# A change to a kernel

A Trainium2 kernel in raw Bass. Each change is traced through the code before it is run; then its result is given, and at the end why.

## The inputs

From the reference program:

~~~python
kernel_name = 'mk_sandwich_d2_jaxref_r8_55eb37'
~~~

The reference program's inputs, by name, type and shape:

~~~text
L0_attn_x: float32 [2, 1024, 256]
L0_attn_wq: float32 [256, 256]
L0_attn_wk: float32 [256, 64]
L0_attn_wv: float32 [256, 64]
L0_attn_wo: float32 [256, 256]
L0_ffn_W_fc: float32 [1024, 256]
L0_ffn_W_proj: float32 [256, 1024]
L1_attn_W_in: float32 [256, 1216]
L1_attn_W_out: float32 [512, 256]
L1_attn_dt_bias: float32 [64]
L1_attn_A_log: float32 [64]
L1_attn_D_param: float32 [64]
L1_attn_B_bias: float32 [64, 64]
L1_attn_C_bias: float32 [64, 64]
L1_attn_rope_freqs: float32 [64, 32]
L1_attn_norm_w: float32 [512]
L1_ffn_factors: float32 [8, 256, 256]
L1_ffn_bias: float32 [256]
~~~

## The kernel

This version passes the check below. Parts that the changes do not touch are left out, as marked.

~~~python
from contextlib import ExitStack
import numpy as np
import concourse.bass as bass
from concourse import mybir
F32 = mybir.dt.float32
BF16 = mybir.dt.bfloat16
ALU = mybir.AluOpType
ACT = mybir.ActivationFunctionType
AX = mybir.AxisListType.X
P = 128
BLOCKS = 4
ARENA = 43392
C = 256
KC = C // P
EPS_LN = 1e-5
H0, G0, D0, WIN = 16, 4, 16, 32
# ... lines 17 to 23 stand in the diff
HID, GROUP = 1024, 64
HK = HID // P
HEADS, HD, NS = 64, 8, 64
DI = HEADS * HD
ROT = NS // 2
EPS_SS = 1e-6
Q = 64
# ... lines 31 to 35 left out
def attention_plan(NT):
    def pieces(i):
        n = i + 1
        if n <= 4:
            nh = 4 // n
            return [(h, nh, 0, n) for h in range(0, H0, nh)]
        nh = 4 // (n - 4)
        return [p for h in range(0, H0, nh) for p in [(q, 1, 0, 4) for q in range(h, h + nh)] + [(h, nh, 4, n - 4)]]
# ... lines 44 to 78 left out
        self.region, self.used = region, 0
# ... lines 80 to 91 left out
def build(nc, x, wq, wk, wv, wo, w_fc, w_proj, w_in, w_out, dt_bias, a_log, d_param, b_bias, c_bias, freqs, norm_w,
          factors, bias, ident_d, cos_d, sin_d, masks_d, reset_d, pick_d, spread_d, steps_d, heads_d, out):
    NB, T, _ = x.shape
    NT = T // P
# ... lines 96 to 99 left out
    with ctx:
        def sb(name, shape, dt=F32):
            return ctx.enter_context(nc.sbuf_tensor(name, shape, dt))
        def sem(name):
            return ctx.enter_context(nc.semaphore(name))
        PS = ctx.enter_context(nc.psum_tensor("PS", [P, 8, 512], F32))
        def psb(bank, n=1):
            return PS[:, bank, :].bitcast(BF16)
        ident = sb("ident", [P, P])
        nident = sb("nident", [P, P])
        identb = sb("identb", [P, P], BF16)
        cosq = sb("cosq", [P, NT, D0])
        sinq = sb("sinq", [P, NT, D0])
        masks = sb("masks", [P, 2 * P + H0 * WIN], BF16)
        maskq, maskk, maskl = masks[:, 0:P], masks[:, P:2 * P], masks[:, 2 * P:]
        wqkv = sb("wqkv", [P, KC, 384])
        wo_s = sb("wo_s", [P, KC, C])
        w_in_s = sb("w_in_s", [P, KC, 2 * DI + 3 * NS])
        w_out_s = sb("w_out_s", [P, DI // P, C])
        nw_s = sb("nw_s", [P, DI // P])
        fsum = sb("fsum", [P, KC, C])
# ... lines 121 to 130 left out
        XT = sb("XT", [P, KC, T])
# ... lines 132 to 140 left out
        sbl = sb
        arena = Arena(region)
        def sb(name, shape, dt=F32):
            return arena.take(*shape[1:], dt=dt, parts=shape[0])
        QT = sb("QT", [SPLIT + 3, H0, T], BF16)
        KT = sb("KT", [SPLIT + 3, G0, T], BF16)
# ... lines 147 to 159 stand in the diff
        MX = sb("MX", [P, 3, H0], BF16)
        MS = sb("MS", [3 * H0, P], BF16)
        ML = sb("ML", [P, H0])
        PL = sb("PL", [P, H0 * WIN])
        PLE = sb("PLE", [P, H0 * WIN])
        PLT = sb("PLT", [P, H0 * WIN])
# ... lines 166 to 168 left out
        RG = sb("RG", [P, 2, H0])
# ... lines 170 to 172 left out
        ATT = sb("ATT", [P, KC, P])
        attention_used = arena.used
        arena = Arena(region)
# ... lines 176 to 178 left out
        YF = arena.take(KC, 512)
        w1T = arena.take(KC, HID)
        w2T = arena.take(HK, C)
        fac = arena.take(KC, RANK, C)
        w1T_d = nc.dram_tensor("w1T_scratch", (P, KC * HID), F32, kind="Internal").ap()
        w2T_d = nc.dram_tensor("w2T_scratch", (P, HK * C), F32, kind="Internal").ap()
        onesc = sbl("onesc", [P, 1])
        touch = sbl("touch", [P, 1])
        gs = sbl("gs", [P, NT])
        arena = Arena(region)
        arena.used = spare_at
# ... lines 190 to 193 left out
        assert arena.used <= attention_used
        arena.used = attention_used
        XF = arena.take(NT, C)
        arena.used = attention_used
        TW = arena.take(2, 2048)
# ... lines 199 to 204 left out
        ternary_used = arena.used
        setup_used = attention_used + 4096
        arena = Arena(region)
# ... lines 208 to 218 left out
        arena.used = shared + 4 * T
# ... lines 220 to 225 left out
        arena.used = shared + 10 * T
# ... lines 227 to 234 left out
        arena.used = shared
# ... lines 236 to 247 left out
        arena.used = max(arena.used, setup_used, prep_used)
# ... lines 249 to 251 left out
        assert ternary_used <= arena.used, (ternary_used, arena.used)
# ... lines 253 to 255 left out
        small_at = arena.used
# ... lines 257 to 260 left out
        loop_used = arena.used
        arena.used = small_at
        masks_f = arena.take(2 * P + H0 * WIN)
# ... lines 264 to 269 left out
        assert arena.used <= small_at + PAIRS * P // 2, arena.used - small_at
        arena.used = shared
# ... lines 272 to 277 left out
        s_w = sem("weights_loaded")
        s_wt = sem("ff_weights_staged")
        s_wb = sem("bf16_identity_ready")
        s_one = sem("constants_set")
        s_x = sem("x_loaded")
        s_va = sem("variance_ready")
        s_rt = sem("root_ready")
        s_xn = sem("xn_ready")
# ... lines 286 to 296 stand in the diff
        s_smu = sem("max_scores_used")
        s_sl = sem("local_scores_ready")
        s_slu = sem("local_scores_used")
        s_ple = sem("local_probs_ready")
        s_plt = sem("local_probs_transposed")
        s_ol = sem("local_out_ready")
# ... lines 303 to 407 left out
        NLOAD = 13
# ... lines 409 to 411 left out
        def at(b, n, back=0):
# ... lines 413 to 416 left out
        def _(sp):
            row = lambda v, n: v.rearrange("(o n) -> o n", o=1).to_broadcast([P, n])
# ... lines 419 to 426 left out
            ):
                sp.dma_start(dst, src, allow_slow_non_contiguous=True).then_inc(s_first, 16)
# ... lines 429 to 439 left out
            ):
                sp.dma_start(dst, src, allow_slow_non_contiguous=True).then_inc(s_w, 16)
            sp.dma_start(TW[:, 0].rearrange("p (k n) -> p k n", k=HK), w_fc.rearrange("(k p) n -> p k n", p=P)).then_inc(s_wt, 16)
            sp.dma_start(TW[:, 1].rearrange("p (k n) -> p k n", k=KC), w_proj.rearrange("(k p) n -> p k n", p=P)).then_inc(s_wt, 16)
            def loop_constants():
                sp.wait_ge(s_fe, 1)
                sp.dma_start(turns_d, FE).then_inc(s_fes, 16)
                sp.wait_ge(s_qxt, NT)
# ... lines 448 to 457 left out
            for b in range(NB):
                for i in range(NT):
                    sp.wait_ge(s_ms, b * NT + i + 1)
                    for j in range(3):
                        sp.dma_start(QT[SPLIT + j:SPLIT + j + 1, :, i * P:(i + 1) * P],
                                     MS[j * H0:(j + 1) * H0, :]).then_inc(s_mr, 16)
                    if b > 0 and i == 1:
                        sp.wait_ge(s_qxt, (b + 1) * NT)
# ... lines 466 to 525 left out
        def _(pool):
# ... lines 527 to 530 left out
            def loop_constants():
                pool.wait_ge(s_qxt, NT)
                pool.wait_ge(s_w, 16 * NLOAD)
# ... lines 534 to 568 left out
            def ternary_weights():
# ... lines 570 to 588 left out
                for w in range(2):
                    nc.gpsimd.tensor_scalar(TGB[:, w], grp(TA[:, w])[:, :, 0], 1.0 / GROUP, None, ALU.mult)
# ... lines 591 to 595 left out
                nc.gpsimd.tensor_scalar(TH, TG, 0.5 + 2.0 ** -9, None, ALU.mult)
                pool.drain()
                wide = lambda t: t.unsqueeze(2).to_broadcast([P, 16, GROUP])
                for w, c, g in quarters:
                    s = slice(c, c + 1024)
                    nc.gpsimd.tensor_tensor(grp(TA[:, w, s]), grp(TWB[:, w, s]), wide(TH[:, w, g:g + 16]), ALU.subtract)
# ... lines 602 to 606 left out
                    nc.gpsimd.tensor_tensor(TA[:, w, s], TR, TA[:, w, s], ALU.subtract)
                    pool.drain()
                    nc.gpsimd.tensor_tensor(grp(TA[:, w, s]), grp(TA[:, w, s]), wide(TG[:, w, g:g + 16]), ALU.mult)
# ... lines 610 to 612 left out
                    nc.gpsimd.tensor_tensor(TW[:, w, s], TW[:, w, s], TA[:, w, s], ALU.subtract)
# ... lines 614 to 619 left out
            def root(b, name, dst, lo=0, hi=NT):
                pool.wait_ge(s_va, rooted(b, name))
                nc.gpsimd.tensor_tensor(dst[:, lo:hi], var[:, lo:hi], power[:, lo:hi], ALU.pow).then_inc(s_rt, 1)
            def attention_constants():
                nc.gpsimd.memset(KT[SPLIT:SPLIT + 3, :, :], 1.0)
                pool.drain()
                for vt in (V, VW):
                    nc.gpsimd.memset(vt[:, :, :, D0 + 1:], 0.0)
                    pool.drain()
                    nc.gpsimd.memset(vt[:, :, :, D0:D0 + 1], 1.0)
                    pool.drain()
                pool.drain().then_inc(s_one, 1)
# ... lines 632 to 653 stand in the diff
                root(b, "att_a", coef, 0, NT - 2)
                root(b, "ff_a", rstd, 0, NT - 2)
                root(b, "att_b", coef, NT - 2, NT)
                root(b, "ff_b", rstd, NT - 2, NT)
                for half in range(2):
                    for k in range(1, HK):
# ... lines 660 to 682 left out
                for name, dst, g in (("gq_0", rstd, 0), ("go_0", coef, 0), ("rk_0", rstd, 0), ("gq_1", rstd, 1),
                                     ("go_1", coef, 1), ("rk_1", rstd, 1), ("out_0", coef, 0), ("out_1", coef, 1)):
                    root(b, name, dst, 4 * g, 4 * g + 4)
        @block.scalar
        def _(act):
            def transposed_input(b, block, lo=0, hi=NT):
                for i in range(lo, hi):
                    act.wait_ge(s_xtp, b * BLOCKS * NT + block * NT + i + 1)
                    nc.scalar.copy(XT[:, :, i * P:(i + 1) * P],
                                   PS[:, 6 + i % 2, 0:KC * P].rearrange("p (k t) -> p k t", k=KC)).then_inc(s_xt, 1)
            act.wait_ge(s_first, 16 * NFIRST)
            nc.scalar.copy(identb[:], ident[:])
            nc.scalar.copy(masks[:], masks_f)
            nc.scalar.mul(nident[:], ident[:], -1.0).then_inc(s_wb, 1)
            weights = [w1T.rearrange("p k h -> p (k h)"), w2T.rearrange("p k c -> p (k c)")]
            def late_constants(n):
                act.wait_ge(s_wtp, n + 1)
                src = PS[:, MAX_BANKS[n % 3], :]
                if n == 0:
                    nc.scalar.copy(rows[:], src[:, 0:4 * PAIRS].rearrange("p (k r) -> p k r", k=4)).then_inc(s_wtc, 1)
                    act.wait_ge(s_kw, 16 * NCONST)
                    act.wait_ge(s_zero, 2)
                    nc.scalar.copy(steps[0:112], steps_f)
                    nc.scalar.copy(heads, heads_f.rearrange("p (k c) -> p k c", k=4)).then_inc(s_kc, 1)
                    act.drain()
                    act.wait_ge(s_fz, 13 * 16)
                else:
                    u = n - 1
                    if n == 8:
                        act.wait_ge(s_pv, nunits - 2 * G0 + 1)
                    nc.scalar.copy(weights[u // 4][:, (u % 4) * 512:(u % 4 + 1) * 512], src).then_inc(s_wtc, 1)
                if n == 8:
                    act.wait_ge(s_wtc, 9)
                    act.dma_start(w1T_d, weights[0]).then_inc(s_wts, 16)
                    act.dma_start(w2T_d, weights[1]).then_inc(s_wts, 16)
# ... lines 718 to 751 stand in the diff
                    if kind == "score":
                        act.wait_ge(s_st, b * nunits + u + 1)
                        act.wait_ge(s_pv, b * nunits + max(u - 2 * G0 + 1, 0))
                        nc.scalar.activation(PB[:, u % (2 * G0), :], PS[:, 2 + u % 2, :], ACT.Exp).then_inc(s_p, 1)
                        if b == 0 and i == NT - 1 and late_slot(step) is not None:
                            late_constants(late_slot(step))
# ... lines 758 to 761 left out
                    elif kind == "local3":
                        act.wait_ge(s_ol, b * NT + i + 1)
                        act.wait_ge(s_ot, b * NT + max(i - 1, 0))
                        nc.scalar.copy(OL2[:, i % 2, :], PS[:, 7, :]).then_inc(s_olc, 1)
                    elif kind == "rows":
                        act.wait_ge(s_mst, b * NT + i + 1)
                        act.wait_ge(s_mr, (b * NT + i) * 48)
                        nc.scalar.copy(MS[:], psb(7)[0:3 * H0, 0:P]).then_inc(s_ms, 1)
                    elif kind == "flush":
                        act.wait_ge(s_pv, b * nunits + sum(s[0] == "score" and s[1] <= i for s in plan))
                        act.wait_ge(s_ot, b * NT + i)
                        nc.scalar.copy(OG[:], PS[:, 4, :]).then_inc(s_og, 1)
                    elif kind == "out2":
                        act.wait_ge(s_att, b * NT + i + 1)
                        nc.scalar.mul(ATT[:], PS[:, 6, 0:KC * P].rearrange("p (k t) -> p k t", k=KC), 0.5).then_inc(s_atc, 1)
                    elif kind == "out3":
                        act.wait_ge(s_wo, b * NT + i + 1)
                        nc.scalar.copy(S[:, i, :], PS[:, 7, 0:C]).then_inc(s_s, 1)
                if b == 0:
                    nc.scalar.activation(rate[64:128], alog[64:128], ACT.Exp)
                    act.drain()
                    nc.scalar.mul(rate[64:128], rate[64:128], -1.0).then_inc(s_na, 1)
                transposed_input(b, 1, 0, 4)
                for half in range(2):
# ... lines 786 to 798 left out
                    if b == 0 and half == 1:
                        act.wait_ge(s_fz, 13 * 16)
                        nc.scalar.mul(NFZ[0:96], FZ[0:96], -1.0).then_inc(s_nz, 1)
                    for c in range(KC):
                        act.wait_ge(s_yf, b * 4 + half * 2 + c + 1)
                        act.wait_ge(s_y, b * 4 + half * 2)
                        nc.scalar.copy(YF[:, c], PS[:, 5 + c, :]).then_inc(s_yfc, 1)
                    act.wait_ge(s_wts, 32 * half)
                    for j in range(2):
                        act.wait_ge(s_y, b * 4 + half * 2 + j + 1)
                        i = half * 4 + 2 * j
                        nc.scalar.copy(S[:, i:i + 2, :].rearrange("p t c -> p (t c)"), PS[:, (7, 5)[j], :]).then_inc(s_s, 2)
                def copy_x(i):
                    act.wait_ge(s_ix, b * NT + i + 1)
                    nc.scalar.copy(XS[:, i, :], PS[:, X_BANKS[i], :]).then_inc(s_xc, 1)
# ... lines 814 to 817 left out
                for g in range(2):
                    w = slice(4 * g, 4 * g + 4)
                    transposed_input(b, 2, 4 * g, 4 * g + 4)
                    for i in range(4 * g, 4 * g + 4):
                        act.wait_ge(s_in, b * NT + i + 1)
                        nc.scalar.copy(BCD[:, i, :], PS[:, 2 + i % 2, 0:3 * NS]).then_inc(s_inc, 1)
# ... lines 824 to 836 left out
                nc.scalar.activation(LN[64:128], PS[64:128, 4:6, :].rearrange("p k t -> p (k t)"), ACT.Ln,
                                     scale=float(NS) ** -0.5).then_inc(s_ln, 1)
# ... lines 839 to 856 left out
                def spread_decays(n, k):
                    act.wait_ge(s_ss, at(b, n, 2))
                    nc.scalar.copy(DEC[:, k % 2, :, 1:16],
                                   CD[:, bass.ds(n, 1), 0:15].to_broadcast([P, 16, 15])).then_inc(s_d0, 1)
# ... lines 861 to 870 left out
                def out_copy(n, k):
                    act.wait_ge(s_yt, at(b, n))
                    act.wait_ge(s_yi, at(b, n, 2))
                    nc.scalar.copy(YC[:, k % 2], PS[:, 6, :]).then_inc(s_yc, 1)
# ... lines 875 to 913 left out
                for i in range(NT + 2):
# ... lines 915 to 918 left out
                    if 0 < i <= NT:
# ... lines 920 to 925 left out
                        nc.scalar.copy(GT[:, n % 2], PS[:, 2 + n % 2, :].rearrange("p (k t) -> p k t", k=4)).then_inc(s_gtc, 1)
                    if i > 1:
                        n = i - 2
                        act.wait_ge(s_so, b * NT + n + 1)
                        nc.scalar.copy(S[:, n, :], PS[:, 4 + n % 2, 0:C]).then_inc(s_s, 1)
                transposed_input(b, 3)
        @block.vector
        def _(dve):
            def moments(src, lo=0, hi=NT, arrived=None):
                for i in range(lo, hi):
                    if arrived is not None:
                        dve.wait_ge(s_s, arrived + i + 1)
                    nc.vector.bn_stats(bst[:, i, :], src[:, i, :])
# ... lines 939 to 947 left out
            def scaled_variance(lo, hi):
                w = slice(lo, hi)
                nc.vector.tensor_tensor(var[:, w], rstd[:, w], rstd[:, w], ALU.mult)
                dve.drain()
                nc.vector.tensor_tensor(var[:, w], var[:, w], mv[:, w, 1], ALU.mult)
# ... lines 953 to 955 left out
            def normalized(b, name, X=X, lo=0, hi=NT):
                dve.wait_ge(s_rt, rooted(b, name))
                for i in range(lo, hi):
                    nc.vector.tensor_scalar(XN[:, i, :], X[:, i, :], mv[:, i, 0:1], rstd[:, i:i + 1], ALU.subtract,
                                            ALU.mult).then_inc(s_xn, 1)
            def added(b, name, block, lo, hi, rms=False):
                w = slice(lo, hi)
                dve.wait_ge(s_rt, rooted(b, name))
                if rms:
                    nc.vector.tensor_tensor(coef[:, w], coef[:, w], rstd[:, w], ALU.mult)
                    dve.drain()
                for i in range(lo, hi):
                    nc.vector.scalar_tensor_tensor(X[:, i, :], S[:, i, :], coef[:, i:i + 1], X[:, i, :], ALU.mult, ALU.add)
                nc.vector.tensor_tensor(mcoef[:, block, w], mv[:, w, 0], coef[:, w], ALU.mult)
# ... lines 970 to 974 left out
                moments(X, lo, hi)
                variance(lo, hi)
                normalized(b, f"ff_{g}", X, lo, hi)
            for b in range(NB):
                dve.wait_ge(s_x, (b + 1) * 16)
                moments(XF if b else X)
# ... lines 981 to 1008 stand in the diff
                    if kind == "max":
                        _, _, h, nh, k0, nk = step
                        dve.wait_ge(s_sm, b * npieces + p + 1)
                        src = PS[:, MAX_BANKS[p % 3], 0:nh * nk * P].rearrange("p (h k) -> p h k", h=nh)
                        nc.vector.reduce_max(MB[:, h:h + nh, k0 // 4], src, AX).then_inc(s_smu, 1)
                        p += 1
                    elif kind == "local1":
                        dve.wait_ge(s_sl, b * NT + i + 1)
                        sl = PS[:, 6, :].rearrange("p (h k) -> p h k", h=H0)
                        nc.vector.reduce_max(ML[:], sl, AX)
                        dve.drain()
                        nc.vector.tensor_tensor(PL[:].rearrange("p (h k) -> p h k", h=H0), sl,
                                                ML[:].unsqueeze(2).to_broadcast([P, H0, WIN]), ALU.subtract).then_inc(s_slu, 1)
# ... lines 1022 to 1025 left out
                    elif kind == "split":
# ... lines 1027 to 1033 left out
                        nc.vector.tensor_scalar(MX[:, 0, :], top, -1.0, None, ALU.mult)
                        dve.drain()
                        nc.vector.scalar_tensor_tensor(NR[:], top, -1.0, MX[:, 0, :], ALU.mult, ALU.subtract)
# ... lines 1037 to 1039 left out
                        nc.vector.tensor_tensor(MX[:, 2, :], NR[:], MX[:, 1, :], ALU.subtract).then_inc(s_mx, 1)
                        dve.drain()
                    elif kind == "out1":
                        if b == 0 and i == NT - 1:
                            dve.wait_ge(s_w, 16 * NLOAD)
                            for k in range(DI // P):
                                nc.vector.tensor_scalar(w_out_s[:, k, :], w_out_s[:, k, :], nw_s[:, k:k + 1], None, ALU.mult)
# ... lines 1047 to 1049 left out
                        for n, o in enumerate((og, ol)):
                            nc.vector.reciprocal(RG[:, n, :].rearrange("p (g h) -> p g h", g=G0), o[:, :, :, D0])
                        dve.drain()
                        for n, (o, a) in enumerate(((og, AG), (ol, AL))):
                            nc.vector.tensor_tensor(a[:].rearrange("p (g h d) -> p g h d", g=G0, h=HPG), o[:, :, :, 0:D0],
                                             RG[:, n, :].rearrange("p (g h) -> p g h",
                                                                   g=G0).unsqueeze(3).to_broadcast([P, G0, HPG, D0]), ALU.mult)
# ... lines 1057 to 1063 left out
                for u in range(2 * HK):
# ... lines 1065 to 1068 left out
                    nc.vector.tensor_tensor(hT[:, u % HK, (u // HK) * 512:(u // HK + 1) * 512], RL[:, u % 2],
                                            RL[:, u % 2], ALU.mult).then_inc(s_hh, 1)
# ... lines 1071 to 1085 left out
                def bc_normalized(g):
                    w, v = slice(4 * g, 4 * g + 4), slice(NT * g, NT * g + NT)
                    dve.wait_ge(s_rt, rooted(b, f"bc_{g}"))
                    nc.vector.tensor_tensor(BN[:, w].rearrange("p t (w n) -> p t w n", w=2),
                                            BCD[:, w, 0:2 * NS].rearrange("p t (w n) -> p t w n", w=2),
                                            rstd[:, v].rearrange("p (t w) -> p t w", w=2).unsqueeze(3).to_broadcast([P, 4, 2, NS]),
                                            ALU.mult).then_inc(s_bd, 1)
# ... lines 1093 to 1123 left out
                nc.vector.tensor_tensor_scan(CUM, RST, PS[:, 4:6, :].rearrange("p k t -> p (k t)"), 0.0, ALU.mult, ALU.add).then_inc(s_cum, 1)
                dve.drain()
                nc.vector.tensor_scalar(LH, CUM, rate[:], None, ALU.mult).then_inc(s_sc, 1)
# ... lines 1127 to 1133 left out
                nc.vector.tensor_tensor(LP[:, 2], LRES, LP[:, 1], ALU.subtract).then_inc(s_lp, 1)
# ... lines 1135 to 1138 left out
                nc.vector.tensor_tensor(WH[64:128].rearrange("h (k s) -> h k s", s=Q),
                                        lh[:, :, Q - 1:Q].to_broadcast([HEADS, T // Q, Q]), ls, ALU.subtract).then_inc(s_lh, 1)
                nc.vector.tensor_tensor(LCH[64:128], lh[:, :, Q - 1].unsqueeze(1).to_broadcast([HEADS, PAIRS, T // Q]),
                                        spread[64:128, 0:PAIRS].unsqueeze(2).to_broadcast([HEADS, PAIRS, T // Q]),
                                        ALU.mult).then_inc(s_lc, 1)
# ... lines 1144 to 1149 left out
                nc.vector.tensor_tensor(LQ[64:128, 2], LS[64:128], LQ[64:128, 1], ALU.subtract).then_inc(s_lq, 1)
# ... lines 1151 to 1159 left out
                def products(n, k):
# ... lines 1161 to 1169 left out
                    nc.vector.scalar_tensor_tensor(PC2, XV[:, 3], g(3), T2[:, k % 2], ALU.add, ALU.mult).then_inc(s_pm, 1)
# ... lines 1171 to 1173 left out
                def mixing(n, k):
# ... lines 1175 to 1177 left out
                    nc.vector.tensor_tensor(MT[:, k % 2].rearrange("p (k t) -> p k t", k=2), PS[:, 2:4, :],
                                            DD[:, k % 2].rearrange("p (k t) -> p k t", k=2), ALU.mult).then_inc(s_mt, 1)
                    dve.wait_ge(s_zc, at(b, n))
                    dve.wait_ge(s_d0, at(b, n))
                    nc.vector.tensor_tensor_scan(SS[:, k % 2].rearrange("p e k -> p (e k)"),
                                                 DEC[:, k % 2].rearrange("p e k -> p (e k)"),
                                                 PS[:, 5, 15:271], 0.0, ALU.mult, ALU.add).then_inc(s_ss, 1)
# ... lines 1185 to 1215 left out
                def gate(i):
                    dve.wait_ge(s_sz, b * NT + i + 1)
                    nc.vector.tensor_tensor(XS[:, i, :], XS[:, i, :], SZ[:, i % 2], ALU.mult).then_inc(s_gg, 1)
# ... lines 1219 to 1222 left out
                def rank_out(lo, hi):
                    for i in range(lo, hi):
                        dve.wait_ge(s_f, b * NT + i + 1)
                        nc.vector.scalar_tensor_tensor(S[:, i, :], PS[:, i % 4, 0:C], RANK ** -0.5, bias_s[:],
                                                       ALU.mult, ALU.add).then_inc(s_s, 1)
# ... lines 1228 to 1268 left out
        def _(pe):
            mm = nc.tensor.matmul
            tr = nc.tensor.transpose
            pe.wait_ge(s_first, 16 * NFIRST)
            pe.wait_ge(s_wb, 1)
            def late_constants(n):
                if n == 0:
                    pe.wait_ge(s_smu, npieces)
                    pe.wait_ge(s_ex, 1)
                    for k in range(4):
                        last = tr(PS[:, MAX_BANKS[0], k * PAIRS:(k + 1) * PAIRS], ex[:, k].rearrange("r h f i -> r (h f i)"), ident[0:PAIRS, 0:PAIRS])
# ... lines 1280 to 1285 left out
                for q in range(4):
                    if u < 4:
                        k, h = u // 2, (u % 2) * 4 + q
                        src = TW[:, 0, h * C + k * P:h * C + (k + 1) * P]
                    else:
                        h, k = (u - 4) * 2 + q // 2, q % 2
                        src = TW[:, 1, k * HID + h * P:k * HID + (h + 1) * P]
                    last = tr(PS[:, MAX_BANKS[n % 3], q * P:(q + 1) * P], src, ident[:])
                last.then_inc(s_wtp, 1)
            def transpose_input(b, block, lo=0, hi=NT):
                for i in range(lo, hi):
# ... lines 1297 to 1299 left out
                    pe.wait_ge(s_xt, b * BLOCKS * NT + block * NT + max(i - 1, 0))
                    for k in range(KC):
                        last = tr(PS[:, 6 + i % 2, k * P:(k + 1) * P], XN[:, i, k * P:(k + 1) * P], ident[:])
                    last.then_inc(s_xtp, 1)
            def transposed(b, block, hi=NT):
                pe.wait_ge(s_xt, b * BLOCKS * NT + block * NT + hi)
# ... lines 1306 to 1336 stand in the diff
                units = [s for s in plan if s[0] == "score"]
                def out_products(n):
                    i, j = units[n * G0][1:3]
                    if j == 0:
                        pe.wait_ge(s_og, b * NT + i)
                    for g in range(G0):
                        v = n * G0 + g
                        pe.wait_ge(s_p, b * nunits + v + 1)
                        mm(PS[32 * g:32 * g + 32, 4, :], V[:, j, g, :], PB[:, v % (2 * G0), :], start=j == 0, stop=j == i,
                           tile_position=(0, 32 * g), skip_group_check=True).then_inc(s_pv, 1)
                for step in plan:
                    kind, i = step[:2]
                    if kind == "max":
                        _, _, h, nh, k0, nk = step
                        pe.wait_ge(s_smu, b * npieces + max(p - 2, 0))
                        bank = PS[:, MAX_BANKS[p % 3], :]
                        for q in range(nh):
                            o = bank[:, q * nk * P:(q + 1) * nk * P]
                            diag = k0 + nk == i + 1
                            last = mm(o, QT[0:SPLIT, h + q, i * P:(i + 1) * P],
                                      KT[0:SPLIT, (h + q) // HPG, k0 * P:(k0 + nk) * P], start=True, stop=not diag, skip_group_check=True)
                            if diag:
                                last = mm(o[:, (nk - 1) * P:], identb[:], maskq, start=False, stop=True, skip_group_check=True)
                        last.then_inc(s_sm, 1)
                        p += 1
                    elif kind == "local1":
                        pe.wait_ge(s_atc, b * NT + max(i - 1, 0))
                        mm(PS[:, 6, :], identb[:], maskl, start=True, stop=True, skip_group_check=True)
                        for h in range(H0):
                            for c in range(4):
                                q0 = i * P + 32 * c
                                w0 = max(q0 - WIN // 2, 0)
                                last = mm(PS[32 * c:32 * c + 32, 6, h * WIN:(h + 1) * WIN],
                                          QT[0:SPLIT, h, q0:q0 + 32], KT[0:SPLIT, h // HPG, w0:w0 + WIN],
                                          start=False, stop=True, tile_position=(0, 32 * c), skip_group_check=True)
                        last.then_inc(s_sl, 1)
                    elif kind == "local3":
                        pe.wait_ge(s_w, 16 * NLOAD)
# ... lines 1375 to 1377 left out
                        for c in range(4):
                            if c:
                                pe.drain()
                            for g in range(G0):
                                r = slice(32 * c, 32 * c + 32)
                                last = mm(PS[32 * g:32 * g + 32, 7, :].rearrange("p (h q) -> p h q", h=HPG)[:, :, r],
                                          VW[r, i, g, :], PLT[r, g * P:(g + 1) * P], start=True, stop=True,
                                          tile_position=(32 * c, 32 * g), skip_group_check=True)
                        last.then_inc(s_ol, 1)
                    elif kind == "rows":
                        pe.wait_ge(s_w, 16 * NLOAD)
                        pe.wait_ge(s_mx, b * NT + i + 1)
                        pe.wait_ge(s_olc, b * NT + i)
                        nc.tensor.transpose(psb(7)[0:3 * H0, 0:P], MX[:].rearrange("p j h -> p (j h)"),
                                            identb[:]).then_inc(s_mst, 1)
# ... lines 1393 to 1503 left out
                pe.wait_ge(s_w, 16 * NLOAD)
# ... lines 1505 to 1552 left out
                def gram(n, k, half):
                    r = k % 2
                    if half == 0:
                        pe.wait_ge(s_w, 16 * NLOAD)
# ... lines 1557 to 1567 left out
                def chunk_sums(n, k):
# ... lines 1569 to 1572 left out
                    for i in range(NT):
                        for h in range(2):
                            w = 2 if i < NT - 1 else 1
                            to = PS[64 * h:64 * h + 64, 5, 16:272].rearrange("p (e k) -> p e k", k=16)
# ... lines 1577 to 1597 left out
                def turn_outputs(n, k):
# ... lines 1599 to 1602 left out
                    for q in range(4):
                        o = q % 2
                        for c in range(2):
                            k = q // 2 * 2 + c
                            to = PS[64 * o:64 * o + 64, 7, k * P:(k + 1) * P].rearrange("p (g r e) -> p g r e", g=4, r=2)
# ... lines 1608 to 1652 left out
                for i in range(NT + 2):
                    if i < NT:
                        pe.wait_ge(s_sz, b * NT + max(i - 1, 0))
                        for c in range(KC):
                            last = mm(PS[:, i % 2, :], XT[:, c, i * P:(i + 1) * P], w_in_s[:, c, 0:DI],
                                      start=c == 0, stop=c == KC - 1)
                        last.then_inc(s_zp, 1)
                    if 0 < i <= NT:
# ... lines 1661 to 1663 left out
                        for k in range(4):
                            last = tr(PS[:, 2 + n % 2, k * P:(k + 1) * P], XS[:, n, k * P:(k + 1) * P], ident[:])
                        last.then_inc(s_gt, 1)
                    if i > 1:
# ... lines 1668 to 1670 left out
                        for k in range(4):
                            last = mm(PS[:, 4 + n % 2, 0:C], GT[:, n % 2, k, :], w_out_s[:, k, :], start=k == 0, stop=k == 3)
                        last.then_inc(s_so, 1)
                for i in range(NT):
# ... lines 1675 to 1679 left out
                    for c in range(KC):
                        last = mm(PS[:, i % 4, 0:C], XT[:, c, i * P:(i + 1) * P], fsum[:, c, :], start=c == 0, stop=c == KC - 1)
                    last.then_inc(s_f, 1)
def constants(T):
    t = np.arange(T, dtype=np.float32)
    inv_freq = (1.0 / 10000.0 ** (np.arange(0, D0, 2, dtype=np.float32) / D0)).astype(np.float32)
    angles = t[:, None] * np.concatenate([inv_freq, inv_freq])[None, :]
    cos, sin = np.cos(angles).astype(np.float32), np.sin(angles).astype(np.float32)
    sin[:, 0:D0 // 2] *= -1
    by_tile = lambda a: np.ascontiguousarray(a.reshape(T // P, P, D0).transpose(1, 0, 2))
    r = np.arange(P)
    masks = np.concatenate([
        np.where(r[None, :] > r[:, None], NEG, 0.0),
        np.where(r[:, None] > r[None, :], NEG, 0.0),
# ... lines 1694 to 1700 stand in the diff
        spread=np.concatenate([r[0:HEADS, None] // 2 == r[None, 0:PAIRS], r[0:HEADS, None] % 2 == r[None, :] // 64],
                              axis=1).astype(np.float32),
        steps=np.concatenate([
            np.where(r[0:64, None] > np.arange(T)[None, :] % Q, NEG, 0.0),
            np.where(r[0:48, None] % 16 == np.arange(T)[None, :] // Q, -1.0, 0.0),
        ], axis=0).astype(np.float32),
        heads=np.stack([(r[:, None] >= 96) & ((r[:, None] - 96) // 8 == k) & (r[:, None] % 4 < 3)
                        & (r[:, None] % 8 // 4 == r[None, :] // 64) for k in range(4)], axis=1
                       ).reshape(P, 4 * P).astype(np.float32))
# ... lines 1710 to 1712 left out
_CONSTANTS = ["ident", "cos", "sin", "masks", "reset", "pick", "spread", "steps", "heads"]
def kernel(**inputs):
# ... lines 1715 to 1719 left out
    made = constants(inputs["L0_attn_x"].shape[1])
    arrays, args = {}, []
    for name in _INS + _CONSTANTS:
        a = _np.ascontiguousarray(inputs[name] if name in _INS else made[name])
        arrays[f"in_{name}_dram"] = a
        args.append(nc.dram_tensor(f"in_{name}_dram", a.shape, _mybir.dt.from_np(a.dtype), kind="ExternalInput").ap())
    shape = inputs["L0_attn_x"].shape
    args.append(nc.dram_tensor("out_0_dram", shape, _mybir.dt.float32, kind="ExternalOutput").ap())
# ... lines 1728 to 1730 left out
~~~

## The check

Each version is built for the chip and then run in the instruction-level simulator with its race detector on. The run must end, and the outputs must be finite and agree with the reference within bounds. A version can fail by a data race, a semaphore race, a deadlock, NaN or inf, wrong values, a read of memory that it has not written, or a refusal by the build. The simulator fills memory that was never written with NaN and refuses most reads of bytes that still belong to an earlier tile. The race detector takes semaphore waits and drains, with what follows from them, as order. Queue order serves between TensorE's matmuls and transposes, except in the row-tile case below; on another engine it does not order a compute instruction's write after an earlier compute instruction's read, whatever the distance. It also counts as data races, when nothing orders them, two engines on one PSUM bank and 32-partition quadrant, reads included; two matmuls from different row tiles of one tiling mode into one bank and quadrant; and two Pool instructions in which different Q7 cores both read or both write the same 16 partitions, the cores being counted from each operand's start partition. A wait on an engine's compute instruction covers its earlier compute instructions. Most reads of SBUF or PSUM bytes last written under another tensor's name are refused, padding included.

## Change 1, to the kernel above

~~~diff
--- before.py
+++ after.py
@@ -17,7 +17,9 @@
 HPG = H0 // G0
 SPLIT = 6 * D0
 NEG = -1e30
-QX_BANKS = ((0, 1, 2), (3, 6, 7))
+QX_BANKS = ((0, 2), (6, 3))
+Q_PARTS = ((0, 1), (0, 0), (1, 2))
+K_PARTS = ((0, 1), (1, 2), (0, 0))
 MAX_BANKS = (0, 1, 5)
 X_BANKS = (0, 1, 2, 3, 2, 3, 2, 3)
 EPS_FF = float(np.finfo(np.float32).eps)
@@ -147,13 +149,10 @@
         V = sb("V", [P, NT, G0, 32])
         VW = sb("VW", [P, NT, G0, 32])
         spare_at = arena.used
-        QK = sb("QK", [P, 2, 20, D0])
-        RA = sb("RA", [P, 20, D0])
-        RB = sb("RB", [P, 20, D0])
-        SP1 = sb("SP1", [P, 2, 20, D0], BF16)
-        SP2 = sb("SP2", [P, 2, 20, D0], BF16)
-        SP3 = sb("SP3", [P, 2, 20, D0], BF16)
-        QX = sb("QX", [P, 2, 20, 6, D0], BF16)
+        RA = sb("RA", [P, 2, 20, D0])
+        RB = sb("RB", [P, 2, 20, D0])
+        SP = sb("SP", [P, 2, 2, 20, 3, D0], BF16)
+        arena.used = spare_at + 4160
         MB = sb("MB", [P, H0, 2])
         NM = sb("NM", [P, H0])
         NR = sb("NR", [P, H0])
@@ -286,11 +285,9 @@
         s_xtp = sem("xn_transposed")
         s_xt = sem("xt_ready")
         s_qkv = sem("qkv_ready")
-        s_qk = sem("qk_copied")
+        s_rd = sem("qk_read")
         s_vv = sem("v_copied")
         s_spl = sem("split_ready")
-        s_qx = sem("kx_ready")
-        s_qxq = sem("qx_ready")
         s_qxt = sem("qx_transposed")
         s_qt = sem("qt_ready")
         s_sm = sem("max_scores_ready")
@@ -632,22 +629,6 @@
             attention_constants()
             for b in range(NB):
                 root(b, "att", rstd)
-                for i in range(NT):
-                    r = i % 2
-                    pool.wait_ge(s_spl, b * NT + i + 1)
-                    pool.wait_ge(s_qxt, b * NT + max(i - 1, 0))
-                    nc.gpsimd.tensor_tensor(touch[:], onesc[:], onesc[:], ALU.mult)
-                    kx = QX[:, r, H0:20]
-                    for dst, part in (
-                        (kx[:, :, 0:1, :], SP1), (kx[:, :, 3:4, :], SP1), (kx[:, :, 5:6, :], SP1),
-                        (kx[:, :, 1:2, :], SP2), (kx[:, :, 4:5, :], SP2), (kx[:, :, 2:3, :], SP3),
-                    ):
-                        src = part[:, r, H0:20, :].unsqueeze(2)
-                        last = nc.gpsimd.tensor_copy(dst, src)
-                    qx = QX[:, r, 0:H0]
-                    for dst, part in ((qx[:, :, 3:4, :], SP2), (qx[:, :, 4:5, :], SP2), (qx[:, :, 5:6, :], SP3)):
-                        nc.gpsimd.tensor_copy(dst, part[:, r, 0:H0, :].unsqueeze(2))
-                    pool.drain().then_inc(s_qx, 1)
                 if b == 0:
                     loop_constants()
                     ternary_weights()
@@ -718,34 +699,26 @@
             for b in range(NB):
                 transposed_input(b, 0)
                 act.wait_ge(s_one, b + 1)
-                for i in range(NT + 2):
-                    if i < NT:
-                        act.wait_ge(s_qkv, b * NT + i + 1)
-                        act.wait_ge(s_spl, b * NT + max(i - 1, 0))
-                        bank = PS[:, 4 + i % 2, :]
-                        nc.scalar.mul(QK[:, i % 2, 0:H0, :], bank[:, 0:256].rearrange("p (h d) -> p h d", d=D0), float(D0) ** -0.5)
-                        nc.scalar.copy(QK[:, i % 2, H0:20, :], bank[:, 256:320].rearrange("p (h d) -> p h d", d=D0))
-                        nc.scalar.copy(V[:, i, :, 0:D0], bank[:, 320:384].rearrange("p (h d) -> p h d", d=D0))
-                        nc.scalar.copy(VW[:, i, :, 0:D0], bank[:, 384:448].rearrange("p (h d) -> p h d", d=D0))
-                        act.drain().then_inc(s_qk, 1)
-                    if 0 < i <= NT:
-                        n = i - 1
-                        act.wait_ge(s_spl, b * NT + n + 1)
-                        act.wait_ge(s_qxt, b * NT + max(n - 1, 0))
-                        qx = QX[:, n % 2, 0:H0]
-                        dst = qx[:, :, 0:3, :]
-                        nc.scalar.copy(dst, SP1[:, n % 2, 0:H0, :].unsqueeze(2).to_broadcast(list(dst.shape))).then_inc(s_qxq, 1)
-                    if i >= 2:
-                        n = i - 2
-                        qxb = QX_BANKS[n % 2]
-                        act.wait_ge(s_qxt, b * NT + n + 1)
-                        nc.scalar.copy(QT[0:SPLIT, 0:8, n * P:(n + 1) * P],
-                                       psb(qxb[0])[0:SPLIT, :].rearrange("p (h t) -> p h t", h=8))
-                        nc.scalar.copy(QT[0:SPLIT, 8:16, n * P:(n + 1) * P],
-                                       psb(qxb[1])[0:SPLIT, :].rearrange("p (h t) -> p h t", h=8))
-                        nc.scalar.copy(KT[0:SPLIT, :, n * P:(n + 1) * P],
-                                       psb(qxb[2])[0:SPLIT, 0:4 * P].rearrange("p (h t) -> p h t", h=4))
-                        act.drain().then_inc(s_qt, 1)
+                def copy_v(t):
+                    act.wait_ge(s_rd, b * NT // 2 + t + 1)
+                    for dst, c in ((V, 320), (VW, 384)):
+                        last = nc.scalar.copy(dst[:, 2 * t:2 * t + 2, :, 0:D0],
+                                              PS[:, 4:6, c:c + 64].rearrange("p t (h d) -> p t h d", d=D0))
+                    last.then_inc(s_vv, 1)
+                def copy_parts(n):
+                    q, k = QX_BANKS[n % 2]
+                    act.wait_ge(s_qxt, b * NT + n + 1)
+                    nc.scalar.copy(QT[0:SPLIT, :, n * P:(n + 1) * P],
+                                   PS[0:SPLIT, q:q + 2, :].bitcast(BF16).rearrange("p b (h t) -> p (b h) t", h=8))
+                    nc.scalar.copy(KT[0:SPLIT, :, n * P:(n + 1) * P],
+                                   psb(k)[0:SPLIT, 0:4 * P].rearrange("p (h t) -> p h t", h=4)).then_inc(s_qt, 1)
+                for t in range(NT // 2):
+                    copy_v(t)
+                    if t > 0:
+                        copy_parts(2 * t - 2)
+                        copy_parts(2 * t - 1)
+                copy_parts(NT - 2)
+                copy_parts(NT - 1)
                 u = 0
                 for step in plan:
                     kind, i = step[:2]
@@ -981,28 +954,26 @@
                 variance()
                 normalized(b, "att", XF if b else X)
                 dve.wait_ge(s_first, 16 * NFIRST)
-                for i in range(NT):
-                    r = i % 2
-                    dve.wait_ge(s_qk, b * NT + i + 1)
-                    dve.wait_ge(s_qx, b * NT + max(i - 1, 0))
-                    dve.wait_ge(s_qxq, b * NT + max(i - 1, 0))
-                    qk = QK[:, r, :, :]
-                    half = D0 // 2
-                    bc = lambda t, a, e: t[:, i, a:e].unsqueeze(1).to_broadcast([P, 20, e - a])
+                for t in range(NT // 2):
+                    r, half = t % 2, D0 // 2
+                    dve.wait_ge(s_qkv, b * NT + 2 * t + 2)
+                    qk = PS[:, 4:6, 0:320].rearrange("p t (h d) -> p t h d", d=D0)
+                    bc = lambda a, x, e: a[:, 2 * t:2 * t + 2, x:e].unsqueeze(2).to_broadcast([P, 2, 20, e - x])
                     nc.vector.tensor_tensor(RA[:], qk, bc(cosq, 0, D0), ALU.mult)
-                    nc.vector.tensor_tensor(RB[:, :, 0:half], qk[:, :, half:], bc(sinq, 0, half), ALU.mult)
-                    nc.vector.tensor_tensor(RB[:, :, half:], qk[:, :, 0:half], bc(sinq, half, D0), ALU.mult)
+                    nc.vector.tensor_tensor(RB[:, :, :, 0:half], qk[:, :, :, half:], bc(sinq, 0, half), ALU.mult)
+                    nc.vector.tensor_tensor(RB[:, :, :, half:], qk[:, :, :, 0:half], bc(sinq, half, D0),
+                                            ALU.mult).then_inc(s_rd, 1)
                     dve.drain()
                     nc.vector.tensor_tensor(RA[:], RA[:], RB[:], ALU.add)
                     dve.drain()
-                    nc.vector.tensor_copy(SP1[:, r], RA[:])
+                    dve.wait_ge(s_qxt, b * NT + max(2 * t - 2, 0))
+                    nc.vector.tensor_copy(SP[:, r, :, :, 0], RA[:])
                     dve.drain()
-                    nc.vector.tensor_tensor(RB[:], RA[:], SP1[:, r], ALU.subtract)
+                    nc.vector.tensor_tensor(RB[:], RA[:], SP[:, r, :, :, 0], ALU.subtract)
                     dve.drain()
-                    nc.vector.tensor_copy(SP2[:, r], RB[:])
+                    nc.vector.tensor_copy(SP[:, r, :, :, 1], RB[:])
                     dve.drain()
-                    nc.vector.tensor_tensor(SP3[:, r], RB[:], SP2[:, r], ALU.subtract)
-                    dve.drain().then_inc(s_spl, 1)
+                    nc.vector.tensor_tensor(SP[:, r, :, :, 2], RB[:], SP[:, r, :, :, 1], ALU.subtract).then_inc(s_spl, 1)
                 p = 0
                 for step in plan:
                     kind, i = step[:2]
@@ -1306,31 +1277,44 @@
             for b in range(NB):
                 transpose_input(b, 0)
                 transposed(b, 0)
-                for i in range(NT + 2):
-                    if i < NT:
-                        bank = PS[:, 4 + i % 2, :]
-                        pe.wait_ge(s_qk, b * NT + max(i - 1, 0))
+                def project_qkv(i):
+                    bank = PS[:, 4 + i % 2, :]
+                    for k in range(KC):
+                        mm(bank[:, 0:384], XT[:, k, i * P:(i + 1) * P], wqkv[:, k, :], start=k == 0, stop=k == KC - 1)
+                    if i == 0:
+                        for row, n, t0 in ((0, 32, 0), (32, 32, 16), (64, 64, 48)):
+                            for k in range(KC):
+                                last = mm(bank[row:row + n, 384:448], XT[:, k, t0:t0 + n], wqkv[:, k, 320:384],
+                                          start=k == 0, stop=k == KC - 1)
+                    else:
                         for k in range(KC):
-                            mm(bank[:, 0:384], XT[:, k, i * P:(i + 1) * P], wqkv[:, k, :], start=k == 0, stop=k == KC - 1)
-                        if i == 0:
-                            for row, n, t0 in ((0, 32, 0), (32, 32, 16), (64, 64, 48)):
-                                for k in range(KC):
-                                    last = mm(bank[row:row + n, 384:448], XT[:, k, t0:t0 + n], wqkv[:, k, 320:384],
-                                              start=k == 0, stop=k == KC - 1)
-                        else:
-                            for k in range(KC):
-                                last = mm(bank[:, 384:448], XT[:, k, i * P - 16:i * P + 112], wqkv[:, k, 320:384],
-                                          start=k == 0, stop=k == KC - 1)
-                        last.then_inc(s_qkv, 1)
-                    if i >= 2:
-                        n = i - 2
-                        pe.wait_ge(s_w, 16 * NLOAD)
-                        pe.wait_ge(s_qx, b * NT + n + 1)
-                        pe.wait_ge(s_qxq, b * NT + n + 1)
-                        pe.wait_ge(s_qt, b * NT + max(n - 1, 0))
-                        for h in range(20):
-                            last = nc.tensor.transpose(psb(QX_BANKS[n % 2][h // 8])[0:SPLIT, (h % 8) * P:(h % 8 + 1) * P], QX[:, n % 2, h].rearrange("p s d -> p (s d)"), identb[:])
-                        last.then_inc(s_qxt, 1)
+                            last = mm(bank[:, 384:448], XT[:, k, i * P - 16:i * P + 112], wqkv[:, k, 320:384],
+                                      start=k == 0, stop=k == KC - 1)
+                    last.then_inc(s_qkv, 1)
+                def turn_parts(n):
+                    q, k = QX_BANKS[n % 2]
+                    pe.wait_ge(s_spl, b * NT // 2 + n // 2 + 1)
+                    pe.wait_ge(s_qt, b * NT + max(n - 1, 0))
+                    for h in range(20):
+                        to = psb(q + h // 8 if h < H0 else k)[:, (h % 8) * P:(h % 8 + 1) * P]
+                        for g, (lo, hi) in enumerate(Q_PARTS if h < H0 else K_PARTS):
+                            part = SP[:, n // 2 % 2, n % 2, h, lo:hi + 1, :]
+                            if lo == hi:
+                                part = part.to_broadcast([P, 2, D0])
+                            last = tr(to[32 * g:32 * g + 32, :], part, identb[:],
+                                      tile_position=(0, 32 * g))
+                    last.then_inc(s_qxt, 1)
+                for t in range(NT // 2):
+                    if t > 0:
+                        pe.wait_ge(s_vv, b * NT // 2 + t)
+                    for i in (2 * t, 2 * t + 1):
+                        project_qkv(i)
+                    if t > 0:
+                        for n in (2 * t - 2, 2 * t - 1):
+                            turn_parts(n)
+                for n in (NT - 2, NT - 1):
+                    turn_parts(n)
+                pe.wait_ge(s_w, 16 * NLOAD)
                 pe.wait_ge(s_qt, (b + 1) * NT)
                 pe.wait_ge(s_one, b + 1)
                 p = u = 0
@@ -1694,7 +1678,7 @@
         np.tile(np.where(np.arange(WIN)[None, :] > (r % WIN)[:, None], NEG, 0.0), (1, H0)),
     ], axis=1).astype(np.float32)
     return dict(
-        ident=np.eye(P, dtype=np.float32), cos=by_tile(cos), sin=by_tile(sin), masks=masks,
+        ident=np.eye(P, dtype=np.float32), cos=by_tile(np.float32(0.5) * cos), sin=by_tile(np.float32(0.5) * sin), masks=masks,
         reset=np.where((r < HEADS)[:, None], 1.0, np.arange(T)[None, :] % Q != 0).astype(np.float32),
         pick=(r[:, None, None] == 32 * (r[None, None, 0:64] // 16) + 2 * (r[None, None, 0:64] % 16) + r[None, 0:2, None]
               ).astype(np.float32),
~~~

### Trace

1. Diff, in order.
- Constants: `QX_BANKS` becomes ((0,2),(6,3)); `Q_PARTS` and `K_PARTS` are new.
- Arena: QK, SP1 to SP3 and QX go. RA and RB grow to two tiles, `SP` holds [2,2,20,3,16] bf16, and `arena.used` is set to spare_at + 4160.
- Semaphores: s_rd is added; s_qk, s_qx and s_qxq go.
- Pool: the per-tile copies into QX go.
- ScalarE: `copy_v` and `copy_parts` replace the QK, QX and QT copies.
- VectorE: rotation reads PSUM banks 4 and 5 by pairs and splits into SP, incrementing s_rd and s_spl.
- TensorE: `project_qkv` and `turn_parts`, with three column-tiled transposes per head.
- Host: cos and sin are halved.

2. Do the six split products survive? The old Q order was parts 0,0,0,1,1,2 against K 0,1,2,0,1,0, giving q0k0, q0k1, q0k2, q1k0, q1k1, q2k0. The new Q rows are 0,1 | 0,0 | 1,2 and the K rows are 0,1 | 1,2 | 0,0. The pairs are q0k0, q1k1, q0k1, q0k2, q1k0, q2k0, which is the same set. Scale: formerly q × 16^-0.5 = 0.25; now q and k each carry 0.5, product 0.25. These numbers agree.

3. Does the arena fit? In 4-byte words: RA 640, RB 640, SP 3840 bf16 = 1920, total 3200. The old group took 640+320+320+960+1920 = 4160, exactly the figure assigned, so later addresses stay put. The body of `arena.take` is left out, so its handling of five free dimensions cannot be read.

4. PSUM banks. Even n uses Q banks 0,1 and K bank 2; odd n uses 6,7 and 3. `psb(q + h // 8 ...)` gives bank q for h 0 to 7, q+1 for 8 to 15; K heads 16 to 19 land at columns 0 to 511 of bank k. The copy merges b and h: stride 1024 = 8 × 128, so the merge is regular. Banks 6 and 7 are also the input transpose banks, but `transposed(b, 0)` waits for all XT copies first.

5. Are the transposes legal? Each takes K = 128, 32 columns, and writes partitions 32g to 32g+31 with `tile_position=(0, 32 * g)`; that matches the output start, as the Trainium skill requires in "TensorE: Matmul & The Clock Gate". The row tile is always 0, so no row-tile conflict arises. Output runs are 128 bf16 elements starting on 256-byte offsets, so pairs fill whole words. Both SP and identb are bf16. Whether the builder takes a three-dimensional or zero-step input here is not shown.

6. Banks 4 and 5 at t=0: TensorE makes s_qkv 2; VectorE waits for 2, reads both banks in three ops, and the third increments s_rd to 1. ScalarE `copy_v(0)` waits for s_rd 1, reads, and makes s_vv 1. TensorE at t=1 waits for s_vv 1 before rewriting. Thus VectorE, ScalarE and TensorE take turns. With NT = 8 the last trip t=3 waits for s_vv 3 and follows the same chain. Before attention reuses bank 4, TensorE waits on `s_qt, (b + 1) * NT`, which comes after the last copy_v on ScalarE.

7. SP slots. VectorE at t=2 writes slot 0 after s_qxt 2, meaning tiles 0 and 1 have been transposed. At t=3 it waits for 4, covering tiles 2 and 3. `turn_parts(n)` waits for s_spl n//2+1 and s_qt n-1; the latter covers the copy of n-2 from the same banks. The slots are guarded.

8. Can the loops lock? TensorE t=1: projects 2,3, then turns 0,1 on s_spl 1 with s_qt 0. ScalarE: copy_v(0), copy_v(1) on s_rd 2, then copy_parts(0),(1). TensorE t=2 needs s_vv 2, available; turn_parts(2) needs s_qt 1 and turn_parts(3) needs s_qt 2, both from ScalarE's t=1 trip. VectorE t=2 needs s_qkv 6 and s_qxt 2. Every link points back, and Pool no longer waits in this chain.

9. RA and RB are single buffers reused at each t. What orders the reuse? Within one trip: the products write RA and RB, a drain, the add, a drain, SP part 0, a drain, `RB[:] = RA - SP`, a drain, SP part 1, a drain. RA's last reader, the subtract into RB, has drains behind it, so the next trip's write of RA is ordered.

10. RB's last reader is different: `nc.vector.tensor_tensor(SP[:, r, :, :, 2], RB[:], SP[:, r, :, :, 1], ALU.subtract).then_inc(s_spl, 1)`. The removed form was `dve.drain().then_inc(s_spl, 1)`, which emptied the engine. Now the increment sits on the op and the loop body ends. The next trip runs `dve.wait_ge(s_qkv, ...)`, the RA product, and then `nc.vector.tensor_tensor(RB[:, :, :, 0:half], ...)`, a write of RB. No drain lies between the read and this write.

11. Does the s_qkv wait supply the order indirectly? For t=1 it asks for 4, met by projections 2 and 3. These follow s_vv 1, hence copy_v(0), hence s_rd 1, whose carrier is the third op of trip 0, before the final subtract. `turn_parts(0)`, the first waiter on s_spl 1, stands after projections 2 and 3. For t=2, s_qkv 6 follows turn_parts(0),(1), which prove s_spl 1, whereas trip 1's last op makes s_spl 2. At t=3, s_qkv 8 follows turn_parts(2),(3), proving s_spl 2, against a needed 3. The proof is always one trip short.

12. Could the s_qxt wait help? It stands after both product writes of RB in the trip, and at t=1 it asks for 0. Under the stated check, VectorE queue order does not order a write after an earlier read. The two accesses touch the same RB bytes: the reader covers all 1280 half-columns and the writer takes the lower half of each head. The pair is unordered from the first trip boundary.

13. At the batch boundary the later phases contain drains, so that reuse is closed. Removed Pool waits leave no s_qx or s_qxq waiter in the printed TensorE or VectorE code.

14. Weighing: arithmetic, banks, slots and progress hold. The lost drain after the last SP write leaves a same-engine write-after-read on RB at t=0 to t=1, independent of timing. A builder refusal over the transpose operand or the hidden arena code is possible but unsupported by any line. The forecast is a data race on RB on VectorE.

Verdict before the run: it fails with a data race (chance of passing: 10 in 100).

### Result

The version was refused by the build.

~~~text
AssertionError: matmul: the stationary operand (lhsT) lowers to [[86784, 128], [0, 2], [1, 16]], which must be a [K, M] pattern with exactly one free dimension (got 3 dims including the partition dim); slice or rearrange lhsT so its free dims merge (the compiler back end: "RHS AP can only have one free dimension")
  line 1712, in kernel: build(nc, *args)
  line 1239, in build: @block.tensor
  line 1314, in _: turn_parts(n)
  line 1304, in turn_parts: last = tr(to[32 * g:32 * g + 32, :], part, identb[:],
~~~

## Trying a fix

The message refuses a `lhsT` of [[86784, 128], [0, 2], [1, 16]]: 86784 is the partition step, 43392 words counted as bf16, and the rest is two free dimensions. They come from `part.to_broadcast([P, 2, D0])` for the pair (0, 0): part 0 read twice with step 0, then 16 elements with step 1. A repeat of 16 columns cannot merge into one step and count. For Q head 0 the pair (0, 1) at g = 0 had passed; `K_PARTS` holds the same repeat at g = 2. A repair can supply 32 adjacent columns for every pair. Storing the parts as 0, 0, 1, 2 does so, with pairs at 1:3, 0:2 and 2:4. Step 10 found a separate fault, the missing drain between the last read of `RB` and its rewrite; that is mended too.

~~~diff
--- before.py
+++ after.py
@@ -19,6 +19,6 @@
 NEG = -1e30
 QX_BANKS = ((0, 2), (6, 3))
-Q_PARTS = ((0, 1), (0, 0), (1, 2))
-K_PARTS = ((0, 1), (1, 2), (0, 0))
+Q_PARTS = ((1, 2), (0, 1), (2, 3))
+K_PARTS = ((1, 2), (2, 3), (0, 1))
 MAX_BANKS = (0, 1, 5)
 X_BANKS = (0, 1, 2, 3, 2, 3, 2, 3)
@@ -152,5 +152,5 @@
         RA = sb("RA", [P, 2, 20, D0])
         RB = sb("RB", [P, 2, 20, D0])
-        SP = sb("SP", [P, 2, 2, 20, 3, D0], BF16)
+        SP = sb("SP", [P, 2, 2, 20, 4, D0], BF16)
         arena.used = spare_at + 4160
         MB = sb("MB", [P, H0, 2])
@@ -969,10 +969,12 @@
                     dve.wait_ge(s_qxt, b * NT + max(2 * t - 2, 0))
                     nc.vector.tensor_copy(SP[:, r, :, :, 0], RA[:])
+                    nc.vector.tensor_copy(SP[:, r, :, :, 1], RA[:])
                     dve.drain()
                     nc.vector.tensor_tensor(RB[:], RA[:], SP[:, r, :, :, 0], ALU.subtract)
                     dve.drain()
-                    nc.vector.tensor_copy(SP[:, r, :, :, 1], RB[:])
+                    nc.vector.tensor_copy(SP[:, r, :, :, 2], RB[:])
                     dve.drain()
-                    nc.vector.tensor_tensor(SP[:, r, :, :, 2], RB[:], SP[:, r, :, :, 1], ALU.subtract).then_inc(s_spl, 1)
+                    nc.vector.tensor_tensor(SP[:, r, :, :, 3], RB[:], SP[:, r, :, :, 2], ALU.subtract)
+                    dve.drain().then_inc(s_spl, 1)
                 p = 0
                 for step in plan:
@@ -1300,6 +1302,4 @@
                         for g, (lo, hi) in enumerate(Q_PARTS if h < H0 else K_PARTS):
                             part = SP[:, n // 2 % 2, n % 2, h, lo:hi + 1, :]
-                            if lo == hi:
-                                part = part.to_broadcast([P, 2, D0])
                             last = tr(to[32 * g:32 * g + 32, :], part, identb[:],
                                       tile_position=(0, 32 * g))
~~~

Every transpose now reads 32 adjacent bf16 columns, the form that passed at g = 0, and the six product pairs are unchanged. `SP` takes 2560 words, so the group needs 3840 of the reserved 4160. The extra copy writes its own bytes behind the same s_qxt wait, and the drain closes the reuse of `RB`. The remaining risk is a fault behind the refused line: the simulator's handling of column-tiled transposes, or reuse in left-out code. Chance of passing: 77 in 100.

The patched version passed the check.

The run confirms that the patched version builds and passes the simulated check; it was not run on a chip. The stored repeat cures the refused operand for the Q and K pairs alike. The passing run does not prove the added `dve.drain()`, as no run tested that hunk alone. The patch gives up 640 words of the reserved space and adds one VectorE copy per trip. No other printed transpose takes a repeated input.

## Why change 1 failed

The rule comes from the build's message: a stationary operand may have only one free dimension, and the transpose passes its input as that operand. Before the change, `QX` held all six parts of a head as stored columns, and `rearrange("p s d -> p (s d)")` made them one contiguous run. The change replaced the stored repeats with a broadcast at the transpose.

On a chip. The build refuses this version, so no program exists and nothing reaches a chip.

The trace in hindsight. Step 5 missed the deciding fault. It noted a "three-dimensional or zero-step input" and left it as not shown, after checking the column count, tile position, output runs and dtype. It never lowered the input to [step, count] pairs. The removed transpose of `QX` and the kept one of `MX` both flatten their input, which pointed to the restriction. Step 14 then called a refusal unsupported by any line, and the verdict named a data race where the build refused the version.

Steps 10 to 12 named a second fault, the write of `RB` after the last subtract with no drain between. By the check's stated rule that reasoning stands, but the failing version never ran, so no run confirms it. In the patched version `dve.drain().then_inc(s_spl, 1)` follows the subtract into slot 3. Step 12's "1280 half-columns" is not a count of elements: `RB` holds 2 × 20 × 16 = 640 fp32 elements per partition.

To carry over. When a change feeds a TensorE transpose or stationary operand from a broadcast or a multi-dimensional slice, write out its [step, count] pairs and confirm that the free dims merge into one; a zero-step dim over a longer run does not.
